# A change to a kernel

A Trainium2 kernel in Tile for eight cores. Each change is traced through the code before it is run; then its result is given, and at the end why.

## The inputs

The reference program's inputs, by name, type and shape, before any split over the cores:

~~~text
x: bfloat16 [2708, 128]
adj: bfloat16 [2708, 2708]
L0_gnn_Wq: bfloat16 [128, 128]
L0_gnn_bq: bfloat16 [128]
L0_gnn_Wk: bfloat16 [128, 128]
L0_gnn_bk: bfloat16 [128]
L0_gnn_Wv: bfloat16 [128, 128]
L0_gnn_bv: bfloat16 [128]
L0_gnn_Ws: bfloat16 [128, 128]
L0_gnn_bs: bfloat16 [128]
L0_gnn_Wb: bfloat16 [384, 1]
L1_gnn_msg_w: bfloat16 [128, 256]
L1_gnn_msg_b: bfloat16 [128]
L1_gnn_upd_w: bfloat16 [128, 256]
L1_gnn_upd_b: bfloat16 [128]
L1_gnn_ln_w: bfloat16 [128]
L1_gnn_ln_b: bfloat16 [128]
~~~

## The kernel

This version passes the check below. Parts that the changes do not touch are left out, as marked.

~~~python
import numpy as np
import ml_dtypes
from concourse import mybir
import concourse.bass as bass
N = 2708
D = 128
NP = 8
R = 113
CS = 341
NT = NP * CS
NB = 11
G = NT // NB
GP = CS // NB
TT = 13
NPS = 5
SL = TT * 128
KT = [(0, 5), (5, 9), (9, 13)]
GRP = [([0], 0, 5, 636), ([1, 2], 5, 13, 1020)]
BIG = -1e30
CAP = 2000.0
MAGIC = 1.5 * 2.0 ** 23
Alu = mybir.AluOpType
Act = mybir.ActivationFunctionType
AX = mybir.AxisListType
F32 = mybir.dt.float32
F16 = mybir.dt.float16
BF = mybir.dt.bfloat16
I32 = mybir.dt.int32
U32 = mybir.dt.uint32
U16 = mybir.dt.uint16
def input_shard_spec():
    return {}
def _consts():
# ... lines 34 to 44 left out
    f32[:, 0:88] = np.tile((np.arange(NB) != 0).astype(np.float32), 8)[None, :]
# ... lines 46 to 49 left out
    f32[:, 115:203] = np.tile(np.arange(NB, dtype=np.int32), 8)[None, :].view(np.float32)
    ids = np.arange(8, dtype=np.float32).reshape(8, 1)
    return b16.astype(ml_dtypes.bfloat16), f32, ids
def pieces(a, b):
    return [(o, min(512, b - o)) for o in range(a, b, 512)]
def kernel(tc, ins, outs):
    nc = tc.nc
    V, S, P, PE, SY = nc.vector, nc.scalar, nc.gpsimd, nc.tensor, nc.sync
    out = outs[0]
    x, adj = ins["x"], ins["adj"]
    cb, cf, cid = _consts()
    db, df, did = (nc.inline_tensor(a, name=n) for a, n in ((cb, "cb"), (cf, "cf"), (cid, "cid")))
    with tc.sbuf_pool(name="w", bufs=1) as w, tc.sbuf_pool(name="wk", bufs=2) as wk, \
            tc.psum_pool(name="ps", bufs=1) as ps:
        def psum(tag, shape, dt=F32, bufs=1):
            return ps.tile(shape, dt, name=tag, tag=tag, bufs=bufs)
        bc = w.tile([128, 776], BF, name="bc")
        fc = w.tile([128, 204], F32, name="fc")
        xs = w.tile([128, 3, 1024], BF, name="xs")
        adjt = [w.tile([128, NT], BF, name=f"adjt{t}") for t in range(3)]
        xo = w.tile([128, 3, D], BF, name="xo")
        S.dma_start(out=bc[:], in_=db[:, :])
# ... lines 72 to 87 left out
        Wq = w.tile([128, 2, D], BF, name="Wqs")
        Wk = w.tile([128, D], BF, name="Wk")
        Wv = w.tile([128, D], BF, name="Wv")
        brow = w.tile([1, 5, D], BF, name="brow")
# ... lines 92 to 96 left out
        bkc16 = w.tile([128, 1], BF, name="bkc16")
# ... lines 98 to 100 left out
        Wb3 = w.tile([128, 3, D], BF, name="Wb3")
        SY.dma_start(out=Wb3[:], in_=ins["L0_gnn_Wb"][:, :].rearrange("(k f) o -> (o k) f", k=3).partition_broadcast(128))
        mw = w.tile([128, 256], BF, name="mw")
        uw = w.tile([128, 256], BF, name="uw")
# ... lines 105 to 108 left out
        lnw = w.tile([128, 2, D], BF, name="lnw")
        SY.dma_start(out=lnw[:, 0, :], in_=ins["L1_gnn_ln_w"][:].partition_broadcast(128))
        SY.dma_start(out=lnw[:, 1, :], in_=ins["L1_gnn_ln_b"][:].partition_broadcast(128))
        pidc = w.tile([128, 1], F32, name="pidc")
        SY.dma_start(out=pidc[:], in_=did[bass.DynSlice(pid, 1), :].rearrange("a b -> (a b)").partition_broadcast(128))
        ident = bc[:, 0:128]
        tri = bc[:, 128:256]
        tri1 = bc[:, 256:384]
        bow = bc[:, 384:512]
# ... lines 118 to 125 left out
        dum = w.tile([128, 512], BF, name="dum")
        V.memset(dum[:], 0.0)
        sm = ps.tile([128, 512], F32, name="sm")
        pk = ps.tile([128, 512], F32, name="pk")
        pk2 = ps.tile([128, 512], F32, name="pk2")
        pdum = psum("pf", [128, 512], F32, NPS)
        for _ in range(13):
# ... lines 133 to 136 left out
        capt = w.tile([128, G], F16, name="capt")
        V.memset(capt[:], CAP - 40.0)
        magic = w.tile([128, 2], F32, name="magic")
        V.memset(magic[:, 0:1], MAGIC)
        V.memset(magic[:, 1:2], -MAGIC)
        onesb = w.tile([1, 128], BF, name="onesb")
        V.memset(onesb[:], 1.0)
        iE0 = w.tile([128, 640], F16, name="iE0")
        P.iota(iE0[:], [[1, 640]], base=0, channel_multiplier=0, allow_small_or_imprecise_dtypes=True)
        iE = w.tile([128, 640], F16, name="iE")
        V.tensor_scalar(iE[:], iE0[:], 0.5, None, Alu.add)
        xT = w.tile([128, NP, CS], BF, name="xT")
        P.memset(xT[:, :, 339:341], 0.0)
        xe = w.tile([128, SL, 1], BF, name="xe")
        for (_, k0, k1, gn) in GRP:
            P.memset(xe[:, k0 * 128 + gn:k1 * 128, :], 0.0)
        mhalf = w.tile([128, 1], F32, name="mhalf")
        P.memset(mhalf[:], -0.5)
        epsc = w.tile([128, 1], F32, name="epsc")
        P.memset(epsc[:], 1e-5)
        x1oT = w.tile([128, CS], BF, name="x1oT")
        P.memset(x1oT[:, 339:341], 0.0)
        x1c = w.tile([128, 3, 128], BF, name="x1c")
        P.memset(x1c[:, :, R:128], 0.0)
        st = [w.tile([128, 648], BF, name=f"st{t}") for t in range(3)]
        for t in range(3):
            E = (KT[t][1] - KT[t][0]) * 128
            P.memset(st[t][:, E:E + 1], 1.0)
        wsb = [w.tile([128, G + 1], F16, name=f"wsb{t}") for t in range(3)]
        R2 = [w.tile([128, G + 1], F16, name=f"R2{t}") for t in range(3)]
# ... lines 167 to 169 left out
        sid = w.tile([128, NB + 1, 128], F16, name="sid")
# ... lines 171 to 173 left out
        halfr = w.tile([1, 128 + G], F16, name="halfr")
        P.memset(halfr[0:1, 0:128], -1023.5)
        P.memset(halfr[0:1, 128:128 + G], 1.0)
        R3 = w.tile([128, 3, 2], F16, name="R3")
        idf = w.tile([128, 64], F32, name="idf")
        V.tensor_copy(idf[:], ident[:, 0:64])
        def warm(n):
            pd = psum("pf", [128, 512], F32, NPS)
            for _ in range(n):
                PE.matmul(pd[:], dum[:, 0:128], dum[:], start=True, stop=True)
        def table(q0):
            pt = psum("pf", [128, 2, 512], BF, NPS)
            for q in range(2):
                for ct in range(3):
                    n = 128 if ct < 2 else 83
                    PE.transpose(pt[:, q, ct * 128:ct * 128 + n], xs[0:n, ct, (q0 + q) * 128:(q0 + q + 1) * 128],
                                 ident[0:n, 0:n])
            (S.copy if q0 < 4 else V.tensor_copy)(xT[:, q0:q0 + 2, 0:339], pt[:, :, 0:339])
        ST = w.tile([128, SL], F16, name="ST")
        Sm = w.tile([128, TT, 128], BF, name="Sm")
        idxw = w.tile([128, TT * 8], U16, name="idxw")
        Gs = w.tile([128, TT], F32, name="Gs")
        V2 = w.tile([128, TT], F32, name="V2")
        bs = w.tile([128, TT], F32, name="bs")
        ro = w.tile([128, TT, 2], F32, name="ro")
        tot = w.tile([128, 3], F16, name="tot")
        offs = w.tile([128, 3, 3], F32, name="offs")
        R1 = [w.tile([128, 512], F16, name=f"R1{t}") for t in range(3)]
        mask = [w.tile([128, NT], BF, name=f"mask{t}") for t in range(3)]
        def pkv(t):
            return pk2[:, 0:G] if t == 2 else pk[:, t * 256:t * 256 + G]
        clt = [w.tile([128, 640], F16, name=f"cl{t}") for t in range(3)]
        def masks(t):
            V.tensor_scalar(mask[t][0:R, :], adjt[t][0:R, :], 0.0, None, Alu.not_equal)
        def words(t, a=0, b=NB + 2):
            mv = mask[t][0:R, :].rearrange("p (c q) -> p q c", q=8)
            for i in range(a, b):
                if i == 0:
                    PE.matmul(pkv(t), halfr[0:1, 0:128], halfr[0:1, 128:128 + G], start=True, stop=False)
                else:
                    PE.matmul(pkv(t), sid[0:R, i - 1, :], mv[:, :, (i - 1) % NB::NB], start=False, stop=(i == NB + 1))
        def counts(t):
            mf = wk.tile([128, G], F32, name="mf")
            S.activation(mf[:], pkv(t), Act.Identity, bias=magic[:, 0:1], scale=1.0 / 2048)
            with nc.allow_low_precision(reason="counts are integers, exact up to the slot capacity"):
                S.activation(R2[t][:, 1:G + 1], mf[:], Act.Identity, bias=magic[:, 1:2], accum_out=tot[:, t:t + 1])
            P.tensor_scalar(offs[:, t, 2:3], tot[:, t:t + 1], 0.5, None, Alu.mult)
        def prefix(t):
            PE.matmul(sm[:, 2 * t:2 * t + 1], tri, tot[:, t:t + 1], start=True, stop=True)
            PE.matmul(sm[:, 2 * t + 1:2 * t + 2], tri1, tot[:, t:t + 1], start=True, stop=True)
            V.tensor_scalar(offs[:, t, 0:2], sm[:, 2 * t:2 * t + 2], CAP, -CAP, Alu.min, Alu.max)
            P.tensor_copy(R1[t][:, 0:1], offs[:, t, 0:1])
            P.tensor_copy(R3[:, t, 1:2], offs[:, t, 0:1])
        def dist(t):
            k0, k1 = KT[t]
            E = (k1 - k0) * 128
            cl = clt[t]
            S.activation(cl[:, 0:E], iE[:, 0:E], Act.Abs, bias=offs[:, t, 1:2])
        def select(t):
            k0, k1 = KT[t]
            E = (k1 - k0) * 128
            V.tensor_tensor_scan(R1[t][:, 1:G], capt[:, 0:G - 1], R2[t][:, 1:G], offs[:, t, 0:1], Alu.min, Alu.add)
            V.tensor_scalar(ST[:, k0 * 128:k1 * 128], clt[t][:, 0:E], offs[:, t, 2:3], None, Alu.is_lt)
        def starts(t):
            E = (KT[t][1] - KT[t][0]) * 128
            P.tensor_scalar(st[t][:, 0:E], iE0[:, 0:E], offs[:, t, 0:1], None, Alu.is_equal)
        def diffs(t):
            V.scalar_tensor_tensor(wsb[t][:, 1:G + 1], pkv(t), 1.0 / 2048, R2[t][:, 1:G + 1], Alu.mult, Alu.subtract)
            V.tensor_tensor(R1[t][:, G:2 * G], wsb[t][:, 1:G + 1], wsb[t][:, 0:G], Alu.subtract)
        def fetch(t, a, b):
            for k in range(a, b):
                lh = ST[:, k * 128:(k + 1) * 128]
                pf = psum("pf", [128, 512], F32, NPS)
                PE.matmul(pf[:, 0:2 * G], lh, R1[t][:, 0:2 * G], start=True, stop=False)
                PE.matmul(pf[:, G:2 * G], lh, R2[t][:, 0:G], start=False, stop=True)
                sg = wk.tile([128, G], BF, name="sg", bufs=3)
                S.activation(sg[:], pf[:, 0:G], Act.Sign, bias=ebias[:, k:k + 1], scale=-1.0,
                             accum_out=Gs[:, k:k + 1])
                jk = wk.tile([128, G], BF, name="jk")
                V.scalar_tensor_tensor(jk[:], sg[:], 1.0, pf[:, G:2 * G], Alu.add, Alu.mult,
                                       accum_out=V2[:, k:k + 1])
        def rowof(t):
            k0, k1 = KT[t]
            for k in range(k0, k1):
                PE.matmul(sm[:, 8 + 2 * k:10 + 2 * k], ST[:, k * 128:(k + 1) * 128], R3[:, t, :], start=True, stop=True)
            V.tensor_copy(ro[:, k0:k1, :], sm[:, 8 + 2 * k0:8 + 2 * k1].rearrange("p (t c) -> p t c", c=2))
        def decode(grp):
            tiles, k0, k1, gn = grp
            T = k1 - k0
            sl = slice(k0, k1)
            Vi = wk.tile([128, 8], I32, name="Vi")
            V.tensor_scalar(Vi[:, 0:T], V2[:, sl], 1024.0, 1023.5, Alu.mult, Alu.add)
            kin = wk.tile([128, 8], F32, name="kin")
            V.tensor_tensor(kin[:, 0:T], ecol[:, sl], ro[:, sl, 1], Alu.subtract)
            yield
            cx = wk.tile([128, 8], I32, name="cx")
            V.tensor_scalar(cx[:, 0:T], Vi[:, 0:T], 11, None, Alu.arith_shift_right)
            bits = wk.tile([128, 8, NB], I32, name="bits")
            V.tensor_tensor(bits[:, 0:T, :], Vi[:, 0:T].unsqueeze(2).to_broadcast([128, T, NB]),
                            shf[:, 0:T, :], Alu.logical_shift_right)
            yield
            V.tensor_scalar(bits[:, 0:T, :], bits[:, 0:T, :], 1, None, Alu.bitwise_and)
            V.tensor_tensor(kin[:, 0:T], kin[:, 0:T], cx[:, 0:T], Alu.subtract)
            yield
            cb_ = wk.tile([128, 8, NB], F32, name="cb_")
            V.tensor_tensor_scan(cb_[:, 0:T, :].rearrange("p t b -> p (t b)"), nfirst[:, 0:T * NB],
                                 bits[:, 0:T, :].rearrange("p t b -> p (t b)"), 0.0, Alu.mult, Alu.add)
            yield
            V.tensor_tensor(cb_[:, 0:T, :], cb_[:, 0:T, :], kin[:, 0:T].unsqueeze(2).to_broadcast([128, T, NB]),
                            Alu.is_le)
            yield
            V.tensor_reduce(bs[:, sl], cb_[:, 0:T, :], AX.X, Alu.add)
            yield
            jf = wk.tile([128, 8], F16, name="jf")
            V.scalar_tensor_tensor(jf[:, 0:T], Gs[:, sl], NB * 0.5, bs[:, sl], Alu.mult, Alu.add)
            yield
            rw = wk.tile([128, 8, 8], F16, name="rw")
            V.tensor_tensor(rw[:, 0:T, :], jf[:, 0:T].unsqueeze(2).to_broadcast([128, T, 8]),
                            blk.unsqueeze(1).to_broadcast([128, T, 8]), Alu.mult)
            yield
            pw = sm[:, 40 + k0 * 8:40 + k1 * 8]
            PE.matmul(pw[:, 0:T * 8], wrapm, rw[:, 0:T, :].rearrange("p t q -> p (t q)"), start=True, stop=True)
            V.tensor_scalar(idxw[:, k0 * 8:k1 * 8], pw[:, 0:T * 8], float(NB * (G - 2) // 2), float(NT - 1),
                            Alu.add, Alu.min)
        def gather(grp, table):
            tiles, k0, k1, gn = grp
            P.indirect_copy(xe[:, k0 * 128:k0 * 128 + gn, :], table[:].rearrange("p q (c o) -> p (q c) o", o=1),
                            idxw[:, k0 * 8:k1 * 8], True)
        P.tensor_copy(R3[:, :, 0], rid.to_broadcast([128, 3]))
        Qs = w.tile([128, SL], F16, name="Qs")
        xoT = w.tile([128, 3, 128], BF, name="xoT")
        qs = w.tile([128, 3, D], F16, name="qs")
        xr = w.tile([128, 3, D], F32, name="xr")
        wT = w.tile([128, 4, D], BF, name="wT")
        def own():
            pt = psum("pf", [128, 1024], BF, NPS)
            for t in range(3):
                PE.transpose(pt[:, t * 128:(t + 1) * 128], xo[:, t, :], ident)
            S.copy(xoT[:].rearrange("p t f -> p (t f)"), pt[:, 0:384])
        def queries():
            for a, dst in ((0, qs), (1, xr)):
                pq = psum("pf", [128, 4, 128], F32, NPS)
                PE.matmul(pq[:, 0:3, :], onesb[:], brow[0:1, a:a + 1, :].to_broadcast([1, 3, D]), start=True, stop=False)
                for t in range(3):
                    PE.matmul(pq[:, t, :], xoT[:, t, :], Wq[:, a, :], start=False, stop=(t == 2))
                S.copy(dst[:], pq[:, 0:3, :])
        def weights():
            pt = psum("pf", [128, 1024], BF, NPS)
            for k in range(4):
                src = (mw if k < 2 else uw)[:, (k % 2) * 128:(k % 2) * 128 + 128]
                PE.transpose(pt[:, k * 128:(k + 1) * 128], src, ident)
            S.copy(wT[:].rearrange("p t f -> p (t f)"), pt[:, 0:512])
        Qs = w.tile([128, SL], F16, name="Qs")
        def qedge(grp):
            tiles, k0, k1, gn = grp
            for t in tiles:
                a, b = KT[t]
                for (o, n) in pieces(a * 128, b * 128):
                    pq = psum("pf", [128, 512], F32, NPS)
                    PE.matmul(pq[:, 0:n], qs[:, t, :], ST[:, o:o + n], start=True, stop=True)
                    S.copy(Qs[:, o:o + n], pq[:, 0:n])
        brkA = w.tile([8, 640], F32, name="brkA")
        brkB = w.tile([64, 512], F32, name="brkB")
        def breaks(grp):
            tiles, k0, k1, gn = grp
            M, E, brk = (8, 640, brkA) if len(tiles) == 1 else (64, 512, brkB)
            for (o, n) in pieces(0, E):
                pb = psum("pf", [128, 512], F32, NPS)
                for i, t in enumerate(tiles):
                    lo = E - o - n + 1
                    PE.matmul(pb[0:M, 0:n], mkw[:, 64 - 32 * i:64 - 32 * i + M], st[t][:, o:o + n],
                              start=(i == 0), stop=False)
                    PE.matmul(pb[0:M, 0:n], mkw[:, 60 - 32 * i:60 - 32 * i + M], st[t][:, lo:lo + n][:, ::-1],
                              start=False, stop=(i == len(tiles) - 1))
                S.copy(brk[:, o:o + n], pb[0:M, 0:n])
        def onehot(grp):
            tiles, k0, k1, gn = grp
            for k in range(k0, k1):
                V.tensor_scalar(Sm[:, k, :], iE0[:, 1:129], ro[:, k, 0:1], None, Alu.is_equal)
        ET = mybir.EngineType
        with tc.manual_schedule(engines={ET.PE, ET.DVE, ET.Activation, ET.Pool}):
# ... lines 355 to 375 left out
            fetch(0, 2, 3)
# ... lines 377 to 382 left out
            for q0 in range(0, NP, 2):
                table(q0)
            dA = decode(GRP[0])
            next(dA)
            for k in range(5, 9):
                fetch(1, k, k + 1)
                next(dA)
            rowof(1)
            for k in range(9, 12):
                fetch(2, k, k + 1)
                next(dA)
            for _ in dA:
                pass
            gather(GRP[0], xT)
            fetch(2, 12, 13)
            rowof(2)
            for _ in decode(GRP[1]):
                pass
            gather(GRP[1], xT)
        own()
        queries()
        starts(0)
        starts(1)
        starts(2)
        bkc = w.tile([128, 1], F32, name="bkc")
        P.tensor_copy(bkc[:], bkc16[:])
        qedge(GRP[0])
        breaks(GRP[0])
        onehot(GRP[0])
        weights()
        qedge(GRP[1])
        breaks(GRP[1])
        onehot(GRP[1])
        nw13 = w.tile([128, D], F32, name="nw13")
        w23 = w.tile([128, D], F32, name="w23")
        nzx = w.tile([128, 3], F32, name="nzx")
        P.tensor_tensor(nw13[:], Wb3[:, 0, :], Wb3[:, 2, :], Alu.add)
        P.tensor_scalar(nw13[:], nw13[:], -1.0, None, Alu.mult)
        P.tensor_tensor(w23[:], Wb3[:, 2, :], Wb3[:, 1, :], Alu.subtract)
        jk2 = w.tile([128, 3, D], F32, name="jk2")
        for t in range(3):
            V.scalar_tensor_tensor(jk2[:, t, :], xr[:, t, :], 1.0, w23[:], Alu.mult, Alu.mult, accum_out=nzx[:, t:t + 1])
        x1 = w.tile([128, 3, D], F32, name="x1")
        x1b = w.tile([128, 3, D], BF, name="x1b")
        SC = float(1.0 / np.sqrt(32.0))
        mv0 = w.tile([128, 3, 2], F32, name="mv0")
        rs0 = w.tile([128, 3], F32, name="rs0")
        def layer0(grp):
            tiles, k0, k1, gn = grp
            nt, T = len(tiles), k1 - k0
            s0, s1 = k0 * 128, k1 * 128
            TK = T // nt
            M, E, brk = (8, 640, brkA) if nt == 1 else (64, 512, brkB)
            xeT = xe[:].rearrange("p e o -> p (e o)")
            pr = wk.tile([128, 1024], BF, name="pr")
            for (o, n) in pieces(s0, s1):
                pkk = psum("pf", [128, 512], F32, NPS)
                PE.matmul(pkk[:, 0:n], Wk[:], xeT[:, o:o + n], start=True, stop=True)
                V.scalar_tensor_tensor(pr[:, o - s0:o - s0 + n], pkk[:, 0:n], bkc[:], Qs[:, o:o + n],
                                       Alu.add, Alu.mult)
            fb = wk.tile([64, 640], F32, name="fb")
            prev = BIG
            for (o, n) in pieces(0, E):
                pl = psum("pf", [128, 512], F32, NPS)
                for i, t in enumerate(tiles):
                    pi = pr[:, i * 512:i * 512 + E]
                    lo = E - o - n
                    PE.matmul(pl[0:M, 0:n], bow[:, 64 - 32 * i:64 - 32 * i + M], pi[:, o:o + n],
                              start=(i == 0), stop=False)
                    PE.matmul(pl[0:M, 0:n], bow[:, 60 - 32 * i:60 - 32 * i + M], pi[:, lo:lo + n][:, ::-1],
                              start=False, stop=(i == nt - 1))
                V.tensor_tensor_scan(fb[0:M, o:o + n], brk[:, o:o + n], pl[0:M, 0:n], prev, Alu.add, Alu.max)
                prev = fb[0:M, o + n - 1:o + n]
            ple = sm[:, 160 + 4 * k0:160 + 4 * k1]
            for k in range(T):
                PE.matmul(ple[:, 4 * k:4 * k + 4], pr[:, k * 128:(k + 1) * 128], bow[:, 64:68], start=True, stop=True)
            ls = wk.tile([128, 8, 4], F32, name="ls")
            S.copy(ls[:, 0:T, :], ple[:, 0:4 * T].rearrange("p (t h) -> p t h", h=4))
            fr = wk.tile([64, 640], F32, name="fr")
            S.copy(fr[0:M, 0:E], fb[0:M, 0:E][:, ::-1])
            pm = psum("pf", [128, 512], F32, NPS)
            pmv = pm[:, 0:TK * 2 * M].rearrange("p (t a c) -> p t a c", a=2, c=M)
            for k in range(TK):
                PE.transpose(pmv[:, k, 0, :], fb[0:M, k * 128:(k + 1) * 128], idf[0:M, 0:M])
            for k in range(TK):
                PE.transpose(pmv[:, k, 1, :], fr[0:M, k * 128:(k + 1) * 128], idf[0:M, 0:M])
            d1 = wk.tile([128, 8, 4], F32, name="d1")
            for i in range(nt):
                sl = slice(i * TK, (i + 1) * TK)
                V.tensor_tensor(d1[:, sl, :], ls[:, sl, :], pmv[:, :, 0, 32 * i:32 * i + 4], Alu.subtract)
            for i in range(nt):
                sl = slice(i * TK, (i + 1) * TK)
                V.tensor_tensor(ls[:, sl, :], ls[:, sl, :], pmv[:, :, 1, 32 * i + 4:32 * i + 8], Alu.subtract)
            V.tensor_tensor(d1[:, 0:T, :], d1[:, 0:T, :], ls[:, 0:T, :], Alu.min)
            pv = wk.tile([128, 8, 132], BF, name="pv")
            S.activation(pv[:, 0:T, 128:132], d1[:, 0:T, :], Act.Exp, scale=SC)
            for (o, n) in pieces(0, T * 128):
                pvp = psum("pf", [128, 512], F32, NPS)
                a, nk = o // 128, n // 128
                PE.matmul(pvp[:, 0:n].rearrange("p (t f) -> p t f", f=128), onesb[:],
                          brow[0:1, 2:3, :].to_broadcast([1, nk, D]), start=True, stop=False)
                for k in range(a, a + nk):
                    PE.matmul(pvp[:, (k - a) * 128:(k - a + 1) * 128], xeT[:, s0 + k * 128:s0 + (k + 1) * 128], Wv[:],
                              start=False, stop=(k == a + nk - 1))
                V.tensor_tensor(pv[:, a:a + nk, 0:128].rearrange("p t (h c) -> p t h c", h=4),
                                pvp[:, 0:n].rearrange("p (t h c) -> p t h c", h=4, c=32),
                                pv[:, a:a + nk, 128:132].unsqueeze(3).to_broadcast([128, nk, 4, 32]), Alu.mult)
            pa = pk
            for i, t in enumerate(tiles):
                a, b = KT[t]
                for k in range(a, b):
                    PE.matmul(pa[:, i * 132:i * 132 + 132], Sm[:, k, :], pv[:, k - k0, :], start=(k == a), stop=(k == b - 1))
            t0 = tiles[0]
            ts = slice(t0, t0 + nt)
            pav = pa[:, 0:nt * 132].rearrange("p (t f) -> p t f", f=132)
            den = wk.tile([128, 2, 4], F32, name="den")
            V.tensor_scalar(den[:, 0:nt, :], pav[:, :, 128:132], 1e-30, None, Alu.max)
            V.reciprocal(den[:, 0:nt, :], den[:, 0:nt, :])
            ob = wk.tile([128, 2, D], F32, name="ob")
            z = wk.tile([128, 2], F32, name="z")
            for i in range(nt):
                V.tensor_tensor(ob[:, i, :].rearrange("p (c h) -> p h c", h=4),
                                pav[:, i, 0:128].rearrange("p (h c) -> p h c", h=4),
                                den[:, i, :].unsqueeze(2).to_broadcast([128, 4, 32]), Alu.mult)
            jk = wk.tile([128, 2, D], F32, name="jk3")
            for i in range(nt):
                V.scalar_tensor_tensor(jk[:, i, :], ob[:, i, :], 1.0, nw13[:], Alu.mult, Alu.mult, accum_out=z[:, i:i + 1])
            V.tensor_tensor(z[:, 0:nt], z[:, 0:nt], nzx[:, ts], Alu.add)
            V.tensor_scalar(z[:, 0:nt], z[:, 0:nt], 80.0, None, Alu.min)
            S.activation(z[:, 0:nt], z[:, 0:nt], Act.Exp)
            y = wk.tile([128, 2, D], F32, name="y")
            V.tensor_tensor(y[:, 0:nt, :], xr[:, ts, :], ob[:, 0:nt, :], Alu.subtract)
            V.tensor_tensor(ob[:, 0:nt, :], ob[:, 0:nt, :], xo[:, ts, :], Alu.add)
            V.tensor_scalar(z[:, 0:nt], z[:, 0:nt], 1.0, None, Alu.add)
            V.reciprocal(z[:, 0:nt], z[:, 0:nt])
            for i in range(nt):
                V.scalar_tensor_tensor(y[:, i, :], y[:, i, :], z[:, i:i + 1], ob[:, i, :], Alu.mult, Alu.add)
            st6 = wk.tile([128, 2, 6], F32, name="st6")
            for i in range(nt):
                V.bn_stats(st6[:, i, :], y[:, i, :])
            for i in range(nt):
                V.bn_aggr(mv0[:, t0 + i, :], st6[:, i, :])
            S.activation(rs0[:, ts], mv0[:, ts, 1], Act.Ln, bias=epsc[:])
            S.activation(rs0[:, ts], rs0[:, ts], Act.Exp, scale=-0.5)
            for i, t in enumerate(tiles):
                V.tensor_scalar(x1b[:, t, :], y[:, i, :], mv0[:, t, 0:1], rs0[:, t:t + 1], Alu.subtract, Alu.mult)
            pt = psum("pf", [128, 1024], BF, NPS)
            for i, t in enumerate(tiles):
                PE.transpose(pt[:, i * 128:(i + 1) * 128], x1b[:, t, :], ident)
            S.copy(x1oT[:, 0:339].rearrange("p (r t) -> p t r", t=3)[:, ts, :],
                   pt[:, 0:nt * 128].rearrange("p (t r) -> p t r", r=128)[:, :, 0:R])
            for i, t in enumerate(tiles):
                V.tensor_scalar(x1[:, t, :], y[:, i, :], mv0[:, t, 0:1], rs0[:, t:t + 1], Alu.subtract, Alu.mult)
        layer0(GRP[0])
        layer0(GRP[1])
        x1T = w.tile([128, NP, CS], BF, name="x1T")
        with tc.collective(replica_groups=[list(range(8))], shared_outs=[x1T[:]], sems=1) as cc:
            (recv,) = cc.sems
            cc.remote_dma_broadcast_einops(x1T[:], x1oT[:], remote_sem=recv, repeat="R p f -> S p R f")
            cc.wait_inc(recv, 16, acquire=[x1T[:]])
        gi = w.tile([128, TT], I32, name="gi")
        V.tensor_scalar(gi[:], Gs[:], 0.5, float(G // 2 - 1), Alu.mult, Alu.add)
        pj = w.tile([128, TT], I32, name="pj")
        V.tensor_scalar(pj[:], gi[:], 1058.0, None, Alu.mult)
        V.tensor_scalar(pj[:], pj[:], 15, None, Alu.arith_shift_right)
        cj = w.tile([128, TT], F32, name="cj")
        V.scalar_tensor_tensor(cj[:], pj[:], -float(GP), gi[:], Alu.mult, Alu.add)
        V.scalar_tensor_tensor(cj[:], cj[:], float(NB), bs[:], Alu.mult, Alu.add)
        V.scalar_tensor_tensor(cj[:], cj[:], 8.0, pj[:], Alu.mult, Alu.add)
        V.tensor_scalar(cj[:], cj[:], float(N - 1), None, Alu.min)
        ir = w.tile([128, TT], F32, name="ir")
        V.tensor_scalar(ir[:], ro[:, :, 0], 24.0, pidc[:], Alu.mult, Alu.add)
        for t in range(3):
            a, b = KT[t]
            V.tensor_scalar(ir[:, a:b], ir[:, a:b], float(8 * t - 24), 0.0, Alu.add, Alu.max)
        V.tensor_scalar(ir[:], ir[:], float(N - 1), None, Alu.min)
        fi = w.tile([128, TT], U32, name="fi")
        V.scalar_tensor_tensor(fi[:], ir[:], float(N), cj[:], Alu.mult, Alu.add)
        ae = w.tile([128, TT], BF, name="ae")
        for k in range(TT):
            P.indirect_dma_start(out=ae[:, k:k + 1], out_offset=None,
                                 in_=adj[:, :].rearrange("a b -> (a b)").rearrange("(a o) -> a o", o=1),
                                 in_offset=bass.IndirectOffsetOnAxis(ap=fi[:, k:k + 1], axis=0))
        Sa = w.tile([128, TT, 128], BF, name="Sa")
        aef = w.tile([128, TT], F32, name="aef")
        for (_, k0, k1, gn) in GRP:
            V.tensor_copy(aef[:, k0:k1], ae[:, k0:k1])
            for k in range(k0, k1):
                V.tensor_scalar(Sa[:, k, :], Sm[:, k, :], aef[:, k:k + 1], None, Alu.mult)
        ss = w.tile([128, 3, D], F16, name="ss")
        yo = w.tile([128, 3, D], BF, name="yo")
        x1p = w.tile([128, 3, D], F32, name="x1p")
        V.tensor_copy(x1c[:, :, 0:R], x1oT[:, 0:339].rearrange("p (r t) -> p t r", t=3))
        pmb = psum("pf", [128, 512], F32, NPS)
        for t in range(3):
            PE.matmul(pmb[:, t * 128:(t + 1) * 128], x1c[:, t, :], wT[:, 0, :], start=True, stop=False)
            PE.matmul(pmb[:, t * 128:(t + 1) * 128], onesb[:], brow[0:1, 3, :], start=False, stop=True)
        S.copy(ss[:].rearrange("p t f -> p (t f)"), pmb[:, 0:384])
        V.tensor_tensor(x1p[:], x1[:], lnw[:, 1:2, :].to_broadcast([128, 3, D]), Alu.add)
        mv1 = w.tile([128, 3, 2, 2], F32, name="mv1")
        rs1 = w.tile([128, 3, 2], F32, name="rs1")
        def norm(src, i, t, c):
            st6 = wk.tile([128, 6], F32, name="st61")
            V.bn_stats(st6[:], src)
            V.bn_aggr(mv1[:, t, c, :], st6[:])
            tmp = wk.tile([128, 1], F32, name="ve")
            V.tensor_scalar(tmp[:], mv1[:, t, c, 1:2], 1e-5, None, Alu.add)
            P.tensor_tensor(rs1[:, t, c:c + 1], tmp[:], mhalf[:], Alu.pow)
        def layer1(grp):
            tiles, k0, k1, gn = grp
            nt, T = len(tiles), k1 - k0
            s0, s1 = k0 * 128, k1 * 128
            xeT = xe[:].rearrange("p e o -> p (e o)")
            g = wk.tile([128, 8, D], BF, name="g")
            for t in tiles:
                for (o, n) in pieces(KT[t][0] * 128, KT[t][1] * 128):
                    ph = psum("pf", [128, 512], F32, NPS)
                    for k in range(o // 128, (o + n) // 128):
                        c = slice(k * 128, (k + 1) * 128)
# ... lines 602 to 605 left out
            for i, t in enumerate(tiles):
# ... lines 607 to 610 left out
                ag = wk.tile([128, 128], BF, name="ag")
# ... lines 612 to 616 left out
                h = wk.tile([128, D], F32, name="h")
# ... lines 618 to 628 left out
        ev = w.tile([R, 3, NP, D], BF, name="ev")
# ... lines 630 to 638 left out
~~~

## The check

Each version is built for the chip and then run in the instruction-level simulator with its race detector on. The run must end, and the outputs must be finite and agree with the reference within bounds. A version can fail by a data race, a semaphore race, a deadlock, NaN or inf, wrong values, a read of memory that it has not written, or a refusal by the build. The simulator fills memory that was never written with NaN and refuses most reads of bytes that still belong to an earlier tile. Tile gives a tile its slot at its first write; tiles of one tag take their slots in the order in which the code first writes them, while other ready work may be reordered; a deadlock over slots is found when the kernel is built.

## Change 1, to the kernel above

~~~diff
--- before.py
+++ after.py
@@ -350,6 +350,168 @@
             tiles, k0, k1, gn = grp
             for k in range(k0, k1):
                 V.tensor_scalar(Sm[:, k, :], iE0[:, 1:129], ro[:, k, 0:1], None, Alu.is_equal)
+        bkc = w.tile([128, 1], F32, name="bkc")
+        P.tensor_copy(bkc[:], bkc16[:])
+        nw13 = w.tile([128, D], F32, name="nw13")
+        w23 = w.tile([128, D], F32, name="w23")
+        nzx = w.tile([128, 3], F32, name="nzx")
+        P.tensor_tensor(nw13[:], Wb3[:, 0, :], Wb3[:, 2, :], Alu.add)
+        P.tensor_scalar(nw13[:], nw13[:], -1.0, None, Alu.mult)
+        P.tensor_tensor(w23[:], Wb3[:, 2, :], Wb3[:, 1, :], Alu.subtract)
+        jk2 = w.tile([128, 3, D], F32, name="jk2")
+        def xrdot():
+            for t in range(3):
+                V.scalar_tensor_tensor(jk2[:, t, :], xr[:, t, :], 1.0, w23[:], Alu.mult, Alu.mult, accum_out=nzx[:, t:t + 1])
+        x1 = w.tile([128, 3, D], F32, name="x1")
+        x1b = w.tile([128, 3, D], BF, name="x1b")
+        SC = float(1.0 / np.sqrt(32.0))
+        mv0 = w.tile([128, 3, 2], F32, name="mv0")
+        rs0 = w.tile([128, 3], F32, name="rs0")
+        def layer0(grp):
+            tiles, k0, k1, gn = grp
+            nt, T = len(tiles), k1 - k0
+            s0, s1 = k0 * 128, k1 * 128
+            TK = T // nt
+            M, E, brk = (8, 640, brkA) if nt == 1 else (64, 512, brkB)
+            xeT = xe[:].rearrange("p e o -> p (e o)")
+            pr = wk.tile([128, 1024], BF, name="pr")
+            for (o, n) in pieces(s0, s1):
+                pkk = psum("pf", [128, 512], F32, NPS)
+                PE.matmul(pkk[:, 0:n], Wk[:], xeT[:, o:o + n], start=True, stop=True)
+                V.scalar_tensor_tensor(pr[:, o - s0:o - s0 + n], pkk[:, 0:n], bkc[:], Qs[:, o:o + n],
+                                       Alu.add, Alu.mult)
+            yield
+            fb = wk.tile([64, 640], F32, name="fb")
+            prev = BIG
+            for (o, n) in pieces(0, E):
+                pl = psum("pf", [128, 512], F32, NPS)
+                for i, t in enumerate(tiles):
+                    pi = pr[:, i * 512:i * 512 + E]
+                    lo = E - o - n
+                    PE.matmul(pl[0:M, 0:n], bow[:, 64 - 32 * i:64 - 32 * i + M], pi[:, o:o + n],
+                              start=(i == 0), stop=False)
+                    PE.matmul(pl[0:M, 0:n], bow[:, 60 - 32 * i:60 - 32 * i + M], pi[:, lo:lo + n][:, ::-1],
+                              start=False, stop=(i == nt - 1))
+                V.tensor_tensor_scan(fb[0:M, o:o + n], brk[:, o:o + n], pl[0:M, 0:n], prev, Alu.add, Alu.max)
+                prev = fb[0:M, o + n - 1:o + n]
+            yield
+            ple = sm[:, 160 + 4 * k0:160 + 4 * k1]
+            for k in range(T):
+                PE.matmul(ple[:, 4 * k:4 * k + 4], pr[:, k * 128:(k + 1) * 128], bow[:, 64:68], start=True, stop=True)
+            ls = wk.tile([128, 8, 4], F32, name="ls")
+            S.copy(ls[:, 0:T, :], ple[:, 0:4 * T].rearrange("p (t h) -> p t h", h=4))
+            fr = wk.tile([64, 640], F32, name="fr")
+            S.copy(fr[0:M, 0:E], fb[0:M, 0:E][:, ::-1])
+            pm = psum("pf", [128, 512], F32, NPS)
+            pmv = pm[:, 0:TK * 2 * M].rearrange("p (t a c) -> p t a c", a=2, c=M)
+            for k in range(TK):
+                PE.transpose(pmv[:, k, 0, :], fb[0:M, k * 128:(k + 1) * 128], idf[0:M, 0:M])
+            for k in range(TK):
+                PE.transpose(pmv[:, k, 1, :], fr[0:M, k * 128:(k + 1) * 128], idf[0:M, 0:M])
+            d1 = wk.tile([128, 8, 4], F32, name="d1")
+            for i in range(nt):
+                sl = slice(i * TK, (i + 1) * TK)
+                V.tensor_tensor(d1[:, sl, :], ls[:, sl, :], pmv[:, :, 0, 32 * i:32 * i + 4], Alu.subtract)
+            for i in range(nt):
+                sl = slice(i * TK, (i + 1) * TK)
+                V.tensor_tensor(ls[:, sl, :], ls[:, sl, :], pmv[:, :, 1, 32 * i + 4:32 * i + 8], Alu.subtract)
+            V.tensor_tensor(d1[:, 0:T, :], d1[:, 0:T, :], ls[:, 0:T, :], Alu.min)
+            pv = wk.tile([128, 8, 132], BF, name="pv")
+            S.activation(pv[:, 0:T, 128:132], d1[:, 0:T, :], Act.Exp, scale=SC)
+            yield
+            for (o, n) in pieces(0, T * 128):
+                pvp = psum("pf", [128, 512], F32, NPS)
+                a, nk = o // 128, n // 128
+                PE.matmul(pvp[:, 0:n].rearrange("p (t f) -> p t f", f=128), onesb[:],
+                          brow[0:1, 2:3, :].to_broadcast([1, nk, D]), start=True, stop=False)
+                for k in range(a, a + nk):
+                    PE.matmul(pvp[:, (k - a) * 128:(k - a + 1) * 128], xeT[:, s0 + k * 128:s0 + (k + 1) * 128], Wv[:],
+                              start=False, stop=(k == a + nk - 1))
+                V.tensor_tensor(pv[:, a:a + nk, 0:128].rearrange("p t (h c) -> p t h c", h=4),
+                                pvp[:, 0:n].rearrange("p (t h c) -> p t h c", h=4, c=32),
+                                pv[:, a:a + nk, 128:132].unsqueeze(3).to_broadcast([128, nk, 4, 32]), Alu.mult)
+            yield
+            pa = pk
+            for i, t in enumerate(tiles):
+                a, b = KT[t]
+                for k in range(a, b):
+                    PE.matmul(pa[:, i * 132:i * 132 + 132], Sm[:, k, :], pv[:, k - k0, :], start=(k == a), stop=(k == b - 1))
+            t0 = tiles[0]
+            ts = slice(t0, t0 + nt)
+            pav = pa[:, 0:nt * 132].rearrange("p (t f) -> p t f", f=132)
+            den = wk.tile([128, 2, 4], F32, name="den")
+            V.tensor_scalar(den[:, 0:nt, :], pav[:, :, 128:132], 1e-30, None, Alu.max)
+            V.reciprocal(den[:, 0:nt, :], den[:, 0:nt, :])
+            ob = wk.tile([128, 2, D], F32, name="ob")
+            z = wk.tile([128, 2], F32, name="z")
+            for i in range(nt):
+                V.tensor_tensor(ob[:, i, :].rearrange("p (c h) -> p h c", h=4),
+                                pav[:, i, 0:128].rearrange("p (h c) -> p h c", h=4),
+                                den[:, i, :].unsqueeze(2).to_broadcast([128, 4, 32]), Alu.mult)
+            jk = wk.tile([128, 2, D], F32, name="jk3")
+            for i in range(nt):
+                V.scalar_tensor_tensor(jk[:, i, :], ob[:, i, :], 1.0, nw13[:], Alu.mult, Alu.mult, accum_out=z[:, i:i + 1])
+            V.tensor_tensor(z[:, 0:nt], z[:, 0:nt], nzx[:, ts], Alu.add)
+            V.tensor_scalar(z[:, 0:nt], z[:, 0:nt], 80.0, None, Alu.min)
+            S.activation(z[:, 0:nt], z[:, 0:nt], Act.Exp)
+            yield
+            y = wk.tile([128, 2, D], F32, name="y")
+            V.tensor_tensor(y[:, 0:nt, :], xr[:, ts, :], ob[:, 0:nt, :], Alu.subtract)
+            V.tensor_tensor(ob[:, 0:nt, :], ob[:, 0:nt, :], xo[:, ts, :], Alu.add)
+            V.tensor_scalar(z[:, 0:nt], z[:, 0:nt], 1.0, None, Alu.add)
+            V.reciprocal(z[:, 0:nt], z[:, 0:nt])
+            for i in range(nt):
+                V.scalar_tensor_tensor(y[:, i, :], y[:, i, :], z[:, i:i + 1], ob[:, i, :], Alu.mult, Alu.add)
+            st6 = wk.tile([128, 2, 6], F32, name="st6")
+            for i in range(nt):
+                V.bn_stats(st6[:, i, :], y[:, i, :])
+            for i in range(nt):
+                V.bn_aggr(mv0[:, t0 + i, :], st6[:, i, :])
+            S.activation(rs0[:, ts], mv0[:, ts, 1], Act.Ln, bias=epsc[:])
+            S.activation(rs0[:, ts], rs0[:, ts], Act.Exp, scale=-0.5)
+            yield
+            for i, t in enumerate(tiles):
+                V.tensor_scalar(x1b[:, t, :], y[:, i, :], mv0[:, t, 0:1], rs0[:, t:t + 1], Alu.subtract, Alu.mult)
+            pt = psum("pf", [128, 1024], BF, NPS)
+            for i, t in enumerate(tiles):
+                PE.transpose(pt[:, i * 128:(i + 1) * 128], x1b[:, t, :], ident)
+            S.copy(x1oT[:, 0:339].rearrange("p (r t) -> p t r", t=3)[:, ts, :],
+                   pt[:, 0:nt * 128].rearrange("p (t r) -> p t r", r=128)[:, :, 0:R])
+            yield
+            for i, t in enumerate(tiles):
+                V.tensor_scalar(x1[:, t, :], y[:, i, :], mv0[:, t, 0:1], rs0[:, t:t + 1], Alu.subtract, Alu.mult)
+        fi = w.tile([128, TT], U32, name="fi")
+        def edgepos():
+            gi = w.tile([128, TT], I32, name="gi")
+            V.tensor_scalar(gi[:], Gs[:], 0.5, float(G // 2 - 1), Alu.mult, Alu.add)
+            pj = w.tile([128, TT], I32, name="pj")
+            V.tensor_scalar(pj[:], gi[:], 1058.0, None, Alu.mult)
+            V.tensor_scalar(pj[:], pj[:], 15, None, Alu.arith_shift_right)
+            cj = w.tile([128, TT], F32, name="cj")
+            V.scalar_tensor_tensor(cj[:], pj[:], -float(GP), gi[:], Alu.mult, Alu.add)
+            V.scalar_tensor_tensor(cj[:], cj[:], float(NB), bs[:], Alu.mult, Alu.add)
+            V.scalar_tensor_tensor(cj[:], cj[:], 8.0, pj[:], Alu.mult, Alu.add)
+            V.tensor_scalar(cj[:], cj[:], float(N - 1), None, Alu.min)
+            ir = w.tile([128, TT], F32, name="ir")
+            V.tensor_scalar(ir[:], ro[:, :, 0], 24.0, pidc[:], Alu.mult, Alu.add)
+            for t in range(3):
+                a, b = KT[t]
+                V.tensor_scalar(ir[:, a:b], ir[:, a:b], float(8 * t - 24), 0.0, Alu.add, Alu.max)
+            V.tensor_scalar(ir[:], ir[:], float(N - 1), None, Alu.min)
+            V.scalar_tensor_tensor(fi[:], ir[:], float(N), cj[:], Alu.mult, Alu.add)
+        ae = w.tile([128, TT], BF, name="ae")
+        def indirect():
+            for k in range(TT):
+                P.indirect_dma_start(out=ae[:, k:k + 1], out_offset=None,
+                                     in_=adj[:, :].rearrange("a b -> (a b)").rearrange("(a o) -> a o", o=1),
+                                     in_offset=bass.IndirectOffsetOnAxis(ap=fi[:, k:k + 1], axis=0))
+        Sa = w.tile([128, TT, 128], BF, name="Sa")
+        aef = w.tile([128, TT], F32, name="aef")
+        def wsum():
+            for (_, k0, k1, gn) in GRP:
+                V.tensor_copy(aef[:, k0:k1], ae[:, k0:k1])
+                for k in range(k0, k1):
+                    V.tensor_scalar(Sa[:, k, :], Sm[:, k, :], aef[:, k:k + 1], None, Alu.mult)
         ET = mybir.EngineType
         with tc.manual_schedule(engines={ET.PE, ET.DVE, ET.Activation, ET.Pool}):
             masks(0)
@@ -396,179 +558,47 @@
             gather(GRP[0], xT)
             fetch(2, 12, 13)
             rowof(2)
+            own()
+            queries()
+            qedge(GRP[0])
             for _ in decode(GRP[1]):
                 pass
             gather(GRP[1], xT)
-        own()
-        queries()
-        starts(0)
-        starts(1)
-        starts(2)
-        bkc = w.tile([128, 1], F32, name="bkc")
-        P.tensor_copy(bkc[:], bkc16[:])
-        qedge(GRP[0])
-        breaks(GRP[0])
-        onehot(GRP[0])
-        weights()
-        qedge(GRP[1])
-        breaks(GRP[1])
-        onehot(GRP[1])
-        nw13 = w.tile([128, D], F32, name="nw13")
-        w23 = w.tile([128, D], F32, name="w23")
-        nzx = w.tile([128, 3], F32, name="nzx")
-        P.tensor_tensor(nw13[:], Wb3[:, 0, :], Wb3[:, 2, :], Alu.add)
-        P.tensor_scalar(nw13[:], nw13[:], -1.0, None, Alu.mult)
-        P.tensor_tensor(w23[:], Wb3[:, 2, :], Wb3[:, 1, :], Alu.subtract)
-        jk2 = w.tile([128, 3, D], F32, name="jk2")
-        for t in range(3):
-            V.scalar_tensor_tensor(jk2[:, t, :], xr[:, t, :], 1.0, w23[:], Alu.mult, Alu.mult, accum_out=nzx[:, t:t + 1])
-        x1 = w.tile([128, 3, D], F32, name="x1")
-        x1b = w.tile([128, 3, D], BF, name="x1b")
-        SC = float(1.0 / np.sqrt(32.0))
-        mv0 = w.tile([128, 3, 2], F32, name="mv0")
-        rs0 = w.tile([128, 3], F32, name="rs0")
-        def layer0(grp):
-            tiles, k0, k1, gn = grp
-            nt, T = len(tiles), k1 - k0
-            s0, s1 = k0 * 128, k1 * 128
-            TK = T // nt
-            M, E, brk = (8, 640, brkA) if nt == 1 else (64, 512, brkB)
-            xeT = xe[:].rearrange("p e o -> p (e o)")
-            pr = wk.tile([128, 1024], BF, name="pr")
-            for (o, n) in pieces(s0, s1):
-                pkk = psum("pf", [128, 512], F32, NPS)
-                PE.matmul(pkk[:, 0:n], Wk[:], xeT[:, o:o + n], start=True, stop=True)
-                V.scalar_tensor_tensor(pr[:, o - s0:o - s0 + n], pkk[:, 0:n], bkc[:], Qs[:, o:o + n],
-                                       Alu.add, Alu.mult)
-            fb = wk.tile([64, 640], F32, name="fb")
-            prev = BIG
-            for (o, n) in pieces(0, E):
-                pl = psum("pf", [128, 512], F32, NPS)
-                for i, t in enumerate(tiles):
-                    pi = pr[:, i * 512:i * 512 + E]
-                    lo = E - o - n
-                    PE.matmul(pl[0:M, 0:n], bow[:, 64 - 32 * i:64 - 32 * i + M], pi[:, o:o + n],
-                              start=(i == 0), stop=False)
-                    PE.matmul(pl[0:M, 0:n], bow[:, 60 - 32 * i:60 - 32 * i + M], pi[:, lo:lo + n][:, ::-1],
-                              start=False, stop=(i == nt - 1))
-                V.tensor_tensor_scan(fb[0:M, o:o + n], brk[:, o:o + n], pl[0:M, 0:n], prev, Alu.add, Alu.max)
-                prev = fb[0:M, o + n - 1:o + n]
-            ple = sm[:, 160 + 4 * k0:160 + 4 * k1]
-            for k in range(T):
-                PE.matmul(ple[:, 4 * k:4 * k + 4], pr[:, k * 128:(k + 1) * 128], bow[:, 64:68], start=True, stop=True)
-            ls = wk.tile([128, 8, 4], F32, name="ls")
-            S.copy(ls[:, 0:T, :], ple[:, 0:4 * T].rearrange("p (t h) -> p t h", h=4))
-            fr = wk.tile([64, 640], F32, name="fr")
-            S.copy(fr[0:M, 0:E], fb[0:M, 0:E][:, ::-1])
-            pm = psum("pf", [128, 512], F32, NPS)
-            pmv = pm[:, 0:TK * 2 * M].rearrange("p (t a c) -> p t a c", a=2, c=M)
-            for k in range(TK):
-                PE.transpose(pmv[:, k, 0, :], fb[0:M, k * 128:(k + 1) * 128], idf[0:M, 0:M])
-            for k in range(TK):
-                PE.transpose(pmv[:, k, 1, :], fr[0:M, k * 128:(k + 1) * 128], idf[0:M, 0:M])
-            d1 = wk.tile([128, 8, 4], F32, name="d1")
-            for i in range(nt):
-                sl = slice(i * TK, (i + 1) * TK)
-                V.tensor_tensor(d1[:, sl, :], ls[:, sl, :], pmv[:, :, 0, 32 * i:32 * i + 4], Alu.subtract)
-            for i in range(nt):
-                sl = slice(i * TK, (i + 1) * TK)
-                V.tensor_tensor(ls[:, sl, :], ls[:, sl, :], pmv[:, :, 1, 32 * i + 4:32 * i + 8], Alu.subtract)
-            V.tensor_tensor(d1[:, 0:T, :], d1[:, 0:T, :], ls[:, 0:T, :], Alu.min)
-            pv = wk.tile([128, 8, 132], BF, name="pv")
-            S.activation(pv[:, 0:T, 128:132], d1[:, 0:T, :], Act.Exp, scale=SC)
-            for (o, n) in pieces(0, T * 128):
-                pvp = psum("pf", [128, 512], F32, NPS)
-                a, nk = o // 128, n // 128
-                PE.matmul(pvp[:, 0:n].rearrange("p (t f) -> p t f", f=128), onesb[:],
-                          brow[0:1, 2:3, :].to_broadcast([1, nk, D]), start=True, stop=False)
-                for k in range(a, a + nk):
-                    PE.matmul(pvp[:, (k - a) * 128:(k - a + 1) * 128], xeT[:, s0 + k * 128:s0 + (k + 1) * 128], Wv[:],
-                              start=False, stop=(k == a + nk - 1))
-                V.tensor_tensor(pv[:, a:a + nk, 0:128].rearrange("p t (h c) -> p t h c", h=4),
-                                pvp[:, 0:n].rearrange("p (t h c) -> p t h c", h=4, c=32),
-                                pv[:, a:a + nk, 128:132].unsqueeze(3).to_broadcast([128, nk, 4, 32]), Alu.mult)
-            pa = pk
-            for i, t in enumerate(tiles):
-                a, b = KT[t]
-                for k in range(a, b):
-                    PE.matmul(pa[:, i * 132:i * 132 + 132], Sm[:, k, :], pv[:, k - k0, :], start=(k == a), stop=(k == b - 1))
-            t0 = tiles[0]
-            ts = slice(t0, t0 + nt)
-            pav = pa[:, 0:nt * 132].rearrange("p (t f) -> p t f", f=132)
-            den = wk.tile([128, 2, 4], F32, name="den")
-            V.tensor_scalar(den[:, 0:nt, :], pav[:, :, 128:132], 1e-30, None, Alu.max)
-            V.reciprocal(den[:, 0:nt, :], den[:, 0:nt, :])
-            ob = wk.tile([128, 2, D], F32, name="ob")
-            z = wk.tile([128, 2], F32, name="z")
-            for i in range(nt):
-                V.tensor_tensor(ob[:, i, :].rearrange("p (c h) -> p h c", h=4),
-                                pav[:, i, 0:128].rearrange("p (h c) -> p h c", h=4),
-                                den[:, i, :].unsqueeze(2).to_broadcast([128, 4, 32]), Alu.mult)
-            jk = wk.tile([128, 2, D], F32, name="jk3")
-            for i in range(nt):
-                V.scalar_tensor_tensor(jk[:, i, :], ob[:, i, :], 1.0, nw13[:], Alu.mult, Alu.mult, accum_out=z[:, i:i + 1])
-            V.tensor_tensor(z[:, 0:nt], z[:, 0:nt], nzx[:, ts], Alu.add)
-            V.tensor_scalar(z[:, 0:nt], z[:, 0:nt], 80.0, None, Alu.min)
-            S.activation(z[:, 0:nt], z[:, 0:nt], Act.Exp)
-            y = wk.tile([128, 2, D], F32, name="y")
-            V.tensor_tensor(y[:, 0:nt, :], xr[:, ts, :], ob[:, 0:nt, :], Alu.subtract)
-            V.tensor_tensor(ob[:, 0:nt, :], ob[:, 0:nt, :], xo[:, ts, :], Alu.add)
-            V.tensor_scalar(z[:, 0:nt], z[:, 0:nt], 1.0, None, Alu.add)
-            V.reciprocal(z[:, 0:nt], z[:, 0:nt])
-            for i in range(nt):
-                V.scalar_tensor_tensor(y[:, i, :], y[:, i, :], z[:, i:i + 1], ob[:, i, :], Alu.mult, Alu.add)
-            st6 = wk.tile([128, 2, 6], F32, name="st6")
-            for i in range(nt):
-                V.bn_stats(st6[:, i, :], y[:, i, :])
-            for i in range(nt):
-                V.bn_aggr(mv0[:, t0 + i, :], st6[:, i, :])
-            S.activation(rs0[:, ts], mv0[:, ts, 1], Act.Ln, bias=epsc[:])
-            S.activation(rs0[:, ts], rs0[:, ts], Act.Exp, scale=-0.5)
-            for i, t in enumerate(tiles):
-                V.tensor_scalar(x1b[:, t, :], y[:, i, :], mv0[:, t, 0:1], rs0[:, t:t + 1], Alu.subtract, Alu.mult)
-            pt = psum("pf", [128, 1024], BF, NPS)
-            for i, t in enumerate(tiles):
-                PE.transpose(pt[:, i * 128:(i + 1) * 128], x1b[:, t, :], ident)
-            S.copy(x1oT[:, 0:339].rearrange("p (r t) -> p t r", t=3)[:, ts, :],
-                   pt[:, 0:nt * 128].rearrange("p (t r) -> p t r", r=128)[:, :, 0:R])
-            for i, t in enumerate(tiles):
-                V.tensor_scalar(x1[:, t, :], y[:, i, :], mv0[:, t, 0:1], rs0[:, t:t + 1], Alu.subtract, Alu.mult)
-        layer0(GRP[0])
-        layer0(GRP[1])
+            breaks(GRP[0])
+            edgepos()
+            indirect()
+            qedge(GRP[1])
+            breaks(GRP[1])
+            lA = layer0(GRP[0])
+            lB = layer0(GRP[1])
+            next(lA)
+            weights()
+            xrdot()
+            next(lA)
+            onehot(GRP[0])
+            next(lB)
+            next(lA)
+            next(lA)
+            next(lB)
+            onehot(GRP[1])
+            next(lA)
+            next(lB)
+            next(lA)
+            next(lB)
+            next(lA)
+            next(lB)
+            next(lB)
+            next(lB)
+            for _ in lA:
+                pass
+            for _ in lB:
+                pass
         x1T = w.tile([128, NP, CS], BF, name="x1T")
         with tc.collective(replica_groups=[list(range(8))], shared_outs=[x1T[:]], sems=1) as cc:
             (recv,) = cc.sems
             cc.remote_dma_broadcast_einops(x1T[:], x1oT[:], remote_sem=recv, repeat="R p f -> S p R f")
             cc.wait_inc(recv, 16, acquire=[x1T[:]])
-        gi = w.tile([128, TT], I32, name="gi")
-        V.tensor_scalar(gi[:], Gs[:], 0.5, float(G // 2 - 1), Alu.mult, Alu.add)
-        pj = w.tile([128, TT], I32, name="pj")
-        V.tensor_scalar(pj[:], gi[:], 1058.0, None, Alu.mult)
-        V.tensor_scalar(pj[:], pj[:], 15, None, Alu.arith_shift_right)
-        cj = w.tile([128, TT], F32, name="cj")
-        V.scalar_tensor_tensor(cj[:], pj[:], -float(GP), gi[:], Alu.mult, Alu.add)
-        V.scalar_tensor_tensor(cj[:], cj[:], float(NB), bs[:], Alu.mult, Alu.add)
-        V.scalar_tensor_tensor(cj[:], cj[:], 8.0, pj[:], Alu.mult, Alu.add)
-        V.tensor_scalar(cj[:], cj[:], float(N - 1), None, Alu.min)
-        ir = w.tile([128, TT], F32, name="ir")
-        V.tensor_scalar(ir[:], ro[:, :, 0], 24.0, pidc[:], Alu.mult, Alu.add)
-        for t in range(3):
-            a, b = KT[t]
-            V.tensor_scalar(ir[:, a:b], ir[:, a:b], float(8 * t - 24), 0.0, Alu.add, Alu.max)
-        V.tensor_scalar(ir[:], ir[:], float(N - 1), None, Alu.min)
-        fi = w.tile([128, TT], U32, name="fi")
-        V.scalar_tensor_tensor(fi[:], ir[:], float(N), cj[:], Alu.mult, Alu.add)
-        ae = w.tile([128, TT], BF, name="ae")
-        for k in range(TT):
-            P.indirect_dma_start(out=ae[:, k:k + 1], out_offset=None,
-                                 in_=adj[:, :].rearrange("a b -> (a b)").rearrange("(a o) -> a o", o=1),
-                                 in_offset=bass.IndirectOffsetOnAxis(ap=fi[:, k:k + 1], axis=0))
-        Sa = w.tile([128, TT, 128], BF, name="Sa")
-        aef = w.tile([128, TT], F32, name="aef")
-        for (_, k0, k1, gn) in GRP:
-            V.tensor_copy(aef[:, k0:k1], ae[:, k0:k1])
-            for k in range(k0, k1):
-                V.tensor_scalar(Sa[:, k, :], Sm[:, k, :], aef[:, k:k + 1], None, Alu.mult)
+        wsum()
         ss = w.tile([128, 3, D], F16, name="ss")
         yo = w.tile([128, 3, D], BF, name="yo")
         x1p = w.tile([128, 3, D], F32, name="x1p")
~~~

### Trace

1. Hunk by hunk.
   - Hunk 1 (350, +168 −6) places `bkc`, `nw13`, `w23`, `nzx`, `jk2`, `x1`, `x1b`, `mv0`, `rs0`, `fi`, `ae`, `Sa` and `aef` ahead of the manual block. `layer0` becomes a generator with seven yields. New functions are `xrdot`, `edgepos`, `indirect` and `wsum`. PSUM used: tag `pf` (5 slots), `sm`, `pk`.
   - Hunk 2 (396 to 558) adds, inside the manual block, `own`, `queries` and `qedge(GRP[0])` before the second decode. After the second gather it adds `breaks(GRP[0])`, `edgepos`, `indirect`, `qedge(GRP[1])`, `breaks(GRP[1])`, the interleaved `lA`/`lB`, `weights`, `xrdot` and `onehot`.
   - The same hunk deletes the old calls after the block, among them `starts(0)`, `starts(1)`, `starts(2)`. It moves the index and `Sa` code; `wsum()` follows the collective.

2. Early Pool writes. `P.tensor_copy(bkc[:], bkc16[:])` and the `nw13`/`w23` operations read tiles filled before: `Wb3` by the printed `SY.dma_start`. The load of `bkc16` is in left-out lines, and its declaration precedes this use as before. All operands are SBUF, so Pool may take them. `nw13` is read in segment 5 of `layer0`, `w23` in `xrdot`. Both are written earlier in the code, and Tile supplies the cross-engine waits.

3. Does the interleaving skip or repeat a segment? Segments of `layer0`: 1 `pr`; 2 `fb`; 3 `ls`, `fr`, `d1`, exp columns of `pv`; 4 values of `pv`; 5 `pa` to exp of `z`; 6 `y` to `rs0`; 7 `x1b`, `x1oT`; 8 `x1`. The calls run A1, A2, B1, A3, A4, B2, A5, B3, A6, B4, A7, B5, B6, B7, and the closing loops run A8 and B8. Each generator gets seven `next` calls against seven yields, so no StopIteration is raised.

4. Do producers precede those segments? `queries()` writes `qs` and `xr` before `qedge(GRP[0])`. `xrdot()` writes `nzx` before A5. `onehot(GRP[0])` stands before A5 and `onehot(GRP[1])` before B5; both read `ro`, filled by `rowof`. `qedge(GRP[1])` writes `Qs` columns 640 to 1663 before B1. `gather(GRP[1], xT)` precedes B1, so `xe` is covered. `weights()` fills `wT` long before `pmb`. These close on those lines.

5. Can slots deadlock under manual order? Pool `wk` has two buffers. `pr`, `fb`, `ls`, `fr`, `d1`, `pv`, `den`, `ob`, `z`, `jk3`, `y`, `st6` are each created once by A and once by B: two live tiles for two slots. A `pf` tile in `layer0` is written and read inside one segment: `pkk`, `pl`, `pm`, `pvp`, `pt` never cross a yield. First trip: A1 uses `pkk` twice for pieces 512 and 128; middle: B4 uses `pvp` twice for 1024 columns; last: B7 uses one `pt`. The sixth tile of the tag waits on an accessor placed earlier in the code, so no backward wait appears.

6. Does sharing `pk` or `sm` mix A and B? A5 writes `pa` columns 0 to 131 and reads them in the same segment through `den` and `ob`. B5 writes 0 to 263 later. The dependency tracking orders the write after A's reads. In `sm`, `ple` takes 160 to 179 for A and 180 to 211 for B; `pw` takes 40 to 143. A `start=True` clears the bits of the bank, not the data, as the Trainium skill's PSUM page states, and these products are single matmuls. B5's sums for tiles 1 and 2 run one after the other, so neither group is open during the other.

7. The indirect DMAs. `edgepos()` comes after `decode(GRP[1])`, so `Gs`, `bs` and `ro` hold all 13 columns. `fi` is written by VectorE, then read by 13 Pool DMAs for k=0, a middle k=6 and k=12. `ae` is read by `wsum()` after the collective, with Tile's semaphores covering the DMA. `Sa` keeps its readers in the left-out part of `layer1`.

8. Now the deleted `starts` calls. `starts(t)` is the printed writer of the body of `st[t]`:
   `P.tensor_scalar(st[t][:, 0:E], iE0[:, 0:E], offs[:, t, 0:1], None, Alu.is_equal)`.
   The other printed write is `P.memset(st[t][:, E:E + 1], 1.0)`, one column: 640 for t=0, 512 for t=1 and 2. Does any added line call `starts`? Neither hunk does. The definition remains and the three printed calls are gone.

9. Could an unseen line fill it? Parts of the manual block are left out, as are lines 167 to 169. Those lines are unchanged, and the old code computed `st` with explicit calls after the block; a second set would have been redundant. This is not decidable to certainty, but the printed lines show no writer.

10. Who reads `st`? `breaks(GRP[0])` has M=8, E=640, pieces (0,512) and (512,128).
    - Piece 0, forward: `st[t][:, o:o + n]` is columns 0 to 511, none written.
    - Piece 0, reversed: lo = 640−0−512+1 = 129, columns 129 to 640. Only column 640 holds the memset 1.0.
    - Piece 1: columns 512 to 639 forward; lo = 1, columns 1 to 128 reversed. None written.
    For `breaks(GRP[1])`, E=512 and one piece: columns 0 to 511 forward and 1 to 512 reversed, for t=1 and t=2. Only column 512 is written.

11. What follows? Does the earlier memset hide the read from slot assignment? It gives `st[t]` its slot, so the read lands in allocated but unwritten bytes. The simulator has NaN there. The matmul against `mkw` carries NaN into `pb`, `S.copy` puts it in `brk`, and the scan `V.tensor_tensor_scan(fb..., brk, pl, prev, Alu.add, Alu.max)` takes it on towards the exponentials and `x1`. No wait or reordering avoids it, since no producer exists to be ordered.

12. Remaining places, briefly. `own()` reads `xo`, loaded in left-out lines, and writes `xoT` through a `pf` tile. `jk2` and `x1b` stay in pool `w` with one tile each; SBUF growth is nil since the same tiles only move. `x1oT` columns 0 to 338 are filled by A7 and B7 before the collective, and 339 to 340 by the early memset.

13. Weighing. The interleaved generators, the shared banks and the moved DMAs all close. The lost `starts` calls stand on every schedule: the first faulty access is the `breaks(GRP[0])` matmul over `st[0]` columns 0 to 511, a read of never-written memory. NaN in later values would be its consequence, so the forecast is the unwritten read, with NaN as the nearest alternative.

Verdict before the run: it reads memory that it has not written, or goes out of bounds (chance of passing: 4 in 100).

### Result

The version read memory that it had not written, or went out of bounds.

~~~text
concourse.bass_interp.WorkerFailure: Worker process crashed during simulation: 1 (exit code 1), 2 (exit code 1), 3 (exit code 1), 4 (exit code 1), 5 (exit code 1), 6 (exit code 1), 7 (exit code 1), 8 (exit code 1)
Worker 1 raised RuntimeError: Attempt to read data for sbuf tensor st0_200 (id: 35) accessed memory that's uninitialized
(The other workers' errors are in this exception's `raised`, and on stderr.)
~~~

## Trying a fix

Steps 8 and 10 found this: the message's `st0_200` is `st[0]`, whose body columns 0 to 639 lost their writer, and `breaks(GRP[0])` reads them. The repair must supply all three `starts` calls before both `breaks` calls; ahead of `own()` Pool makes them before the second gather.

~~~diff
--- before.py
+++ after.py
@@ -559,4 +559,7 @@
             fetch(2, 12, 13)
             rowof(2)
+            starts(0)
+            starts(1)
+            starts(2)
             own()
             queries()
~~~

The three calls fill columns 0 to 639 of `st[0]` and 0 to 511 of `st[1]` and `st[2]` before `breaks` reads them. They need `iE0` and `offs`, which `fetch` of tile 2 already depends on, so no backward wait should appear on Pool. No tile is added. The remaining risk is a fault in the interleaved generators or the moved indirect DMAs that the first read hid; their order appears sound. Chance of passing: 90 in 100.

The patched version passed the check.

The run confirms that the three calls, placed before both `breaks` calls, suffice for the interleaved program on its inputs in the simulator; the patched version was not run on a chip. The text before the run is too strict where it asks for all three calls before both `breaks` calls: `breaks(GRP[0])` needs only `starts(0)` before it, and `breaks(GRP[1])` needs `starts(1)` and `starts(2)`. No run shows that those last two calls are needed; that rests on the printed lines. The patch cures the fault, since the data is computed again, and takes back only the loss of the three calls. It does put three compares ahead of the second gather in Pool's order. No run tested the interleaving or the moved indirect DMAs alone.

## Why change 1 failed

The rule comes from the check: a version can fail by a read of memory that it has not written. The early `P.memset` gives `st[t]` its slot and fills one column, which does not cover the body that `breaks` reads. Before the change the three explicit `starts` calls stood ahead of `breaks`. A chip would be harmed too, by the code: no instruction computes the segment starts of tile 0, and no printed one computes those of tiles 1 and 2, so `brk` would be built from leftover bytes.

The trace in hindsight. The forecast was right. Step 8 decided it, by seeing that the three calls were gone, and step 10 gave the reading columns correctly. Step 1 is false where it says "+168 −6": the first hunk goes from 6 lines to 168, which is 162 added and none removed. Step 11 is false where it says that the matmul "carries NaN into `pb`": the simulator stopped at the read, so nothing reached `pb`. Step 9 left open whether an unseen line fills `st`; the message settles that for tile 0. Steps 2 and 12 rested on left-out loads. The trace named no second fault, and the pass of the patched version showed none.

To carry over. When a change moves a block of calls into another region and deletes the old block, tick off each deleted call against the new code. For a missing one, find which columns it alone wrote and who still reads them.
